# A change to a kernel

A Trainium2 kernel in raw Bass. Each change is traced through the code before it is run; then its result is given, and at the end why.

## The inputs

The reference program's inputs, by name, type and shape:

~~~text
x: float32 [8, 64, 512]
ctx_768: float32 [8, 1601, 384]
L0_xattn_Wq: float32 [512, 512]
L0_xattn_bq: float32 [512]
L0_xattn_Wk: float32 [384, 512]
L0_xattn_bk: float32 [512]
L0_xattn_Wv: float32 [384, 512]
L0_xattn_bv: float32 [512]
L0_xattn_Wo: float32 [512, 512]
L0_xattn_bo: float32 [512]
L0_attn_Wq: float32 [512, 512]
L0_attn_Wkv: float32 [512, 128]
L0_attn_Wk: float32 [128, 512]
L0_attn_Wv: float32 [128, 0]
L0_attn_Wo: float32 [512, 512]
L0_attn_q_g: float32 [32]
L0_attn_k_g: float32 [32]
L0_ffn_router_w: float32 [512, 8]
L0_ffn_router_b: float32 [8]
L0_ffn_w1: float32 [8, 512, 2048]
L0_ffn_b1: float32 [8, 2048]
L0_ffn_w2: float32 [8, 2048, 512]
L0_ffn_b2: float32 [8, 512]
~~~

## The kernel

This version passes the check below. Parts that the changes do not touch are left out, as marked.

~~~python
from contextlib import ExitStack
import concourse.bass as bass
from concourse import mybir
ALU = mybir.AluOpType
ACT = mybir.ActivationFunctionType
AX = mybir.AxisListType
F32 = mybir.dt.float32
F32R = mybir.dt.float32r
U32 = mybir.dt.uint32
I32 = mybir.dt.int32
P = 128
BANK = 512
LN_EPS = 1e-5
def kernel_body(nc, x, ctx_t, wq, bq_t, wk, bk_t, wv, bv_t, wo, bo, router_w, router_b,
                                w1, b1_t, w2, b2, out):
    B, NQ, D = x.shape
    DC, NK = ctx_t.shape[1:]
    T = B * NQ
    TT = T // P
    KD = D // P
    KC = DC // P
    HEADS, HD = 16, D // 16
# ... lines 23 to 26 left out
    E, _, HID = w1.shape
# ... lines 28 to 30 left out
    CHUNKS = len(CHUNK_TILES)
# ... lines 32 to 38 left out
    HALF = P // 2
# ... lines 40 to 48 left out
    HG = HID // (4 * P)
    HT = HID // P
# ... lines 51 to 57 stand in the diff
    BT = len(ROWS)
    MOST = -(-T // BLOCK)
    assert TT == D // P
    MAX_BLOCKS = (TOP_K * T + E * (BLOCK - 1)) // BLOCK + 1
    TABLE = MAX_BLOCKS + 1
    GROUP = 16
    ENDS = 3
# ... lines 65 to 67 left out
    xn_dram = nc.dram_tensor("xn_scratch", (T, D), F32, kind="Internal").ap()
    out_flat = out.rearrange("b q d -> (b q) d")
    x_rows = x.rearrange("b q d -> (b q) d").rearrange("(t p) d -> p t d", p=P)
    out_rows = out.rearrange("b q d -> (b q) d").rearrange("(t p) d -> p t d", p=P)
    ctx_view = ctx_t.rearrange("b (c p) n -> b p c n", p=P)
    with ExitStack() as stack:
        def sb(name, shape, dt, where=stack):
            return where.enter_context(nc.sbuf_tensor(name, shape, dt))
        def sem(name):
            return stack.enter_context(nc.semaphore(name))
        ps = stack.enter_context(nc.psum_tensor("ps", [P, 8, BANK], F32))
# ... lines 79 to 167 left out
        sel = place("sel", [P, TT, BLOCK], F32R, moe)
        xg_raw = place("xg_raw", [P, BT, D], F32, moe)
        xg_mix = place("xg_mix", [P, KD, 2, BLOCK], F32R, moe)
        pad_to(LOW, "moe_pad", moe)
        acc = place("acc", [P, TT, D], F32, moe)
# ... lines 173 to 180 left out
        y_gated = place("y_gated", [P, BT, D], F32, moe)
# ... lines 182 to 184 left out
        past = place("past", [P, TABLE, TABLE], F32, moe)
        past_n = place("past_n", [P, TABLE, TABLE], F32, moe)
# ... lines 187 to 194 left out
        before = place("before", [P, P], F32, moe)
        slot_no = place("slot_no", [P, BLOCK], F32, moe)
        b1_cur = sb("b1_cur", [P, 1, HT], F32, moe)
        token_no = sb("token_no", [P, TT], F32, moe)
        gates_e = sb("gates_e", [P, E, TT, 2], F32R, moe)
        who = sb("who", [P, 1, TT, 4], F32R, moe)
        from_end = sb("from_end", [P, TT], F32, moe)
        others = sb("others", [P, TT, E], F32, moe)
        idx_next = sb("idx_next", [P, BT], U32, moe)
        idx_cur = sb("idx_cur", [P, BT], U32, moe)
        gate_next = sb("gate_next", [P, BT], F32, moe)
        gate_cur = sb("gate_cur", [P, BT], F32, moe)
        key_raw = sb("key_raw", [P, 1, TT], F32, moe)
        key_wrap = sb("key_wrap", [P, 1, TT], F32, moe)
        key_cur = sb("key_cur", [P, 1, TT], F32, moe)
# ... lines 210 to 224 left out
        block_no = sb("block_no", [P, TABLE], F32, moe)
        count_sb = sb("count_sb", [P, E], F32, moe)
        rank_e = sb("rank_e", [P, E, TT], F32, moe)
# ... lines 228 to 233 left out
        base = sb("base", [P, TABLE], F32, moe)
        left = sb("left", [P, TABLE], F32, moe)
        left2 = sb("left2", [P, TABLE], F32, moe)
        order = sb("order", [P, TABLE], F32, moe)
        two_more = sb("two_more", [P, TABLE], F32, moe)
        owner_held = sb("owner_held", [P, TABLE], F32, moe)
        base_unordered = sb("base_unordered", [P, TABLE], F32, moe)
        limits = sb("limits", [P, ENDS], F32, moe)
        table_f = sb("table_f", [P, TABLE + ENDS], F32, moe)
        table = sb("table", [P, TABLE + ENDS], I32, moe)
# ... lines 244 to 277 left out
        gates_ready, gates_turned, gates_high, gates_split = sem("gates_ready"), sem("gates_turned"), sem("gates_high"), sem("gates_split")
# ... lines 279 to 285 stand in the diff
        b1_set, gate_set, key_set, sel_ready = sem("b1_set"), sem("gate_set"), sem("key_set"), sem("sel_ready")
        xg_high, xg_low = sem("xg_high"), sem("xg_low")
# ... lines 288 to 290 left out
        y_taken = [sem(f"y_taken{i}") for i in range(BT)]
# ... lines 292 to 302 left out
        PIECES = 2
# ... lines 304 to 324 left out
        HIDDEN_AHEAD = 2
# ... lines 326 to 333 stand in the diff
            return PIECES * (HG * b + group) + piece + 1
# ... lines 335 to 342 stand in the diff
            return pe.matmul(acc_ap, a_lo, b_hi, start=False, stop=stop)
        block = stack.enter_context(nc.Block())
        @block.sync
        def _(sp):
# ... lines 347 to 406 left out
            sp.dma_start(acc[:], x_rows).then_inc(x1_loaded, 16)
            sp.dma_start(bo_bc[:], bo.rearrange("(o n) -> o n", o=1).broadcast_to([P, D])).then_inc(bo_loaded, 16)
            sp.dma_start(rw_raw[:], router_w.rearrange("(k p) e -> p k e", p=P)).then_inc(small_loaded, 16)
            sp.dma_start(rb_bc[:], router_b.rearrange("(o n) -> o n", o=1).broadcast_to([P, E])).then_inc(small_loaded, 16)
# ... lines 411 to 414 left out
            def load_w1(e, g, slot):
                cols = slice(g * BANK, (g + 1) * BANK)
                src = w1_view[e, :, :, cols] if isinstance(e, int) else \
                    w1_view[bass.ds(e, 1), :, :, cols].rearrange("o p k h -> (o p) k h")
                sp.dma_start(w_raw[slot][:, 0], src).then_inc(w1_loaded[slot], 16)
            def load_w2(e, g, slot):
                src = w2_view[e, g] if isinstance(e, int) else \
                    w2_view[bass.ds(e, 1), g].rearrange("o p j d -> (o p) j d")
                sp.dma_start(w_raw[slot][:, 1], src).then_inc(w2_loaded[slot], 16)
            load_w1(0, 0, 0)
            load_w2(0, 0, 0)
            sp.wait_ge(pv_taken, B + 1)
            load_w1(0, 1, 1)
# ... lines 428 to 444 stand in the diff
            nc.gpsimd.memset(ident[:], 0.0).then_inc(zeroed, 1)
# ... lines 446 to 464 left out
            def split_ctx(job_plus_1, c, loaded, free=None):
# ... lines 466 to 473 left out
                nc.gpsimd.tensor_tensor(ctx_lo[slot][:, :, 0:n], ctx_raw[slot][:, :, 0:n],
                                        ctx_hi[slot][:, :, 0:n].bitcast(F32), ALU.subtract).then_inc(ctx_split, 1)
            def place_queries(b, g):
                for half in range(2):
                    for quad in range(HPG):
                        rows, cols = slice(HD * quad, HD * (quad + 1)), slice(NQ * (quad % 2), NQ * (quad % 2 + 1))
# ... lines 480 to 543 left out
            nc.gpsimd.tensor_tensor(b2_mix[CROSS_LANES, :], b2_sb[:], b2_mix[HIGH_LANES, :].bitcast(F32),
                                    ALU.subtract).then_inc(b2_split, 1)
# ... lines 546 to 551 left out
            nc.gpsimd.tensor_tensor(rw_lo[:], rw_raw[:], rw_hi[:].bitcast(F32), ALU.subtract).then_inc(rw_split, 1)
# ... lines 553 to 562 left out
            nc.gpsimd.iota(limits[:], pattern=[[GROUP, ENDS]], base=GROUP, channel_multiplier=0,
                           allow_small_or_imprecise_dtypes=True).then_inc(rows_cleared, 1)
            nc.gpsimd.memset(two_more[:], 2.0).then_inc(rows_cleared, 1)
            nc.gpsimd.memset(gate_next[:], 0.0).then_inc(rows_cleared, 1)
            nc.gpsimd.memset(idx_next[:].bitcast(F32), 0.0).then_inc(rows_cleared, 1)
            nc.gpsimd.memset(h_sum[:, :, P:BLOCK], 0.0).then_inc(rows_cleared, 1)
            pool.wait_ge(numbers_ready, 6)
# ... lines 570 to 613 stand in the diff
                nc.scalar.activation(warmed[:, i:i + 1], ones[:, 0:1], fn)
# ... lines 615 to 619 left out
            for i in range(2):
                ks = slice(i * KD // 2, (i + 1) * KD // 2)
                nc.scalar.copy(wq_hi[:, ks, :], wq_raw[:, ks, :]).then_inc(wq_high, 1)
# ... lines 623 to 627 left out
            def proj_high_part(unit, n, bank):
                kind, a, c = unit
                act.wait_ge(proj_ready, n + 1)
                if kind == "keys":
                    m = KEYS_EVEN[c]
                    for i in range(2):
                        rows = slice(i * HALF, (i + 1) * HALF)
# ... lines 635 to 673 left out
            def step(b, s, before, last=False):
                act.wait_ge(negmax_ready, STEPS * b + s + 1)
                w = KEY0[FULL]
                nc.scalar.activation(probs[:, 0:w].rearrange("p (c k) -> p c k", c=FULL),
                                     ps[:, SCORE_BANK:SCORE_BANK + FULL, 0:KEYS[0]], ACT.Exp,
                                     bias=negmax[:, 0:1], accum_out=rowsum[:, 0:1]).then_inc(exp_done, 1)
                nc.scalar.activation(probs[:, w:NK], ps[:, SCORE_BANK + FULL, 0:KEYS[FULL]], ACT.Exp,
                                     bias=negmax[:, 0:1], accum_out=rowsum[:, 1:2]).then_inc(exp_done, 1)
                has_job = not (last and s >= CHUNKS)
                if has_job:
                    job_high(b, s, range(EARLY))
                for c in range(CHUNKS):
                    act.wait_ge(pt_ready, CHUNKS * (STEPS * b + s) + c + 1)
                    n = CHUNK_TILES[c]
                    nc.scalar.copy(pt_mix[:, TILE0[c]:TILE0[c] + n, 0, :],
                                   ps[:, SCORE_BANK + c, 0:n * P].rearrange("p (t r) -> p t r", t=n)
                                   ).then_inc(pt_high, 1)
                if last and s == CHUNKS - 1:
                    act.wait_ge(scaled, B - 1)
                    context_high(slice(0, TILES_BEFORE * P))
                if has_job:
                    job_high(b, s, range(EARLY, UNITS[s % CHUNKS]))
                if last and s == CHUNKS:
                    act.wait_ge(wo_loaded, 16)
                    nc.scalar.copy(wo_hi[:], wo_raw[:]).then_inc(wo_high, 1)
# ... lines 699 to 714 left out
            def w1_high_piece(group, piece, b=0):
                slot = group % 2
                if piece == 0:
                    act.wait_ge(w1_loaded[slot], 16 * (HG // 2 * b + group // 2 + 1))
                nc.scalar.copy(w_hi[slot][:, 0, piece_of(piece), :], w_raw[slot][:, 0, piece_of(piece), :]
                               ).then_inc(w1_high, 1)
            def w2_high_piece(group, piece, b=0):
                slot = group % 2
                if piece == 0:
                    act.wait_ge(w2_loaded[slot], 16 * (HG // 2 * b + group // 2 + 1))
# ... lines 725 to 746 left out
            for lanes in (HIGH_LANES, CROSS_LANES):
# ... lines 748 to 758 stand in the diff
                                     bias=b1_cur[:, 0, c:c + 1]).then_inc(h_parted, 1)
# ... lines 760 to 762 left out
            def weight_high(b, c):
                g, i = c // 4, c % 4
                if i < 2:
# ... lines 766 to 810 stand in the diff
        @block.vector
        def _(dve):
            steps = [0]
            def step(ins):
                steps[0] += 1
                ins.then_inc(vector_step, 1)
                dve.wait_ge(vector_step, steps[0])
# ... lines 818 to 823 left out
            def normalised(src, dst, tiles, n):
# ... lines 825 to 831 left out
                for t in tiles:
                    nc.vector.tensor_scalar(dst[:, t, :], src[:, t, :], mv[:, t, 0:1], rstd[:, t:t + 1],
                                            ALU.subtract, ALU.mult).then_inc(xn_ready, 1)
# ... lines 835 to 865 left out
            def proj_low_part(unit, n, bank):
                kind, a, c = unit
                dve.wait_ge(proj_high, n + 1)
                if kind == "keys":
                    m = KEYS_EVEN[c]
                    cols = slice(KEY0[c], KEY0[c] + m)
                    for i in range(2):
                        rows, other = slice(i * HALF, (i + 1) * HALF), slice((1 - i) * HALF, (2 - i) * HALF)
# ... lines 874 to 1042 left out
            nc.vector.tensor_scalar(negtop[:], top[:, :, 0], -1.0, None, ALU.mult).then_inc(negtop_ready, 1)
# ... lines 1044 to 1053 left out
            nc.vector.scalar_tensor_tensor(out=others[:], in0=keep[:], scalar=1.0,
                                           in1=from_end[:].rearrange("p (t o) -> p t o", o=1).broadcast_to([P, TT, E]),
                                           op0=ALU.subtract, op1=ALU.mult).then_inc(vector_step, 1)
# ... lines 1057 to 1063 left out
            nc.vector.tensor_tensor(gates[:], egk[:], ginv[:].rearrange("p (t o) -> p t o", o=1).broadcast_to([P, TT, E]),
                                    ALU.mult).then_inc(gates_ready, 1)
            dve.wait_ge(gates_ready, 1)
            by_expert = gates[:].rearrange("p t e -> p e t")
            step(nc.vector.tensor_copy(gates_e[:, :, :, 0], by_expert))
            nc.vector.tensor_tensor(gates_e[:, :, :, 1], by_expert, gates_e[:, :, :, 0].bitcast(F32), ALU.subtract)
            dve.wait_ge(numbers_ready, 7)
# ... lines 1071 to 1081 stand in the diff
                dve.wait_ge(key_set, 3 * b + 2)
# ... lines 1083 to 1111 stand in the diff
            def sum_hidden(b, c, n):
                dve.wait_ge(h_parted, HT * b + c + 1)
                nc.vector.tensor_tensor(h_sum[:, c % 4, 0:n], ps[:, hidden_bank(c), 0:n], h_part[:, c % 2, 0:n],
                                        ALU.add).then_inc(h_summed, 1)
            def relu_low(b, c, n):
                dve.wait_ge(h_high, HT * b + c + 1)
                nc.vector.scalar_tensor_tensor(out=h_mix[:, c % 4, 1, 0:n], in0=h_sum[:, c % 4, 0:n], scalar=0.0,
                                               in1=h_mix[:, c % 4, 0, 0:n].bitcast(F32), op0=ALU.max,
                                               op1=ALU.subtract).then_inc(h_split, 1)
# ... lines 1121 to 1126 left out
            def sum_outputs(b, n):
                for m in range(KD):
                    dve.wait_ge(y_product, KD * b + m + 1)
                    nc.vector.tensor_reduce(yt[:, m, 0:n], ps[:, m, 0:2 * BLOCK].rearrange("p (i s) -> p s i", i=2)[:, 0:n, :],
                                            AX.X, ALU.add).then_inc(y_summed, 1)
            dve.wait_ge(rows_cleared, 5)
# ... lines 1133 to 1139 stand in the diff
                                    ALU.subtract).then_inc(gates_split, 1)
# ... lines 1141 to 1143 left out
            step(nc.vector.tensor_scalar(count_sb[:, 0:1], count_sb[:, 0:1], float(WIDE), 0.0, ALU.subtract, ALU.max))
            step(nc.vector.tensor_scalar(some[:], count, 0.0, None, ALU.is_gt))
# ... lines 1146 to 1152 left out
            by_block = lambda v: v.rearrange("p (b o) -> p b o", o=1)
            by_other = lambda v: v.rearrange("p (o e) -> p o e", o=1)
            experts_wide, blocks_wide = [P, TABLE, E], [P, TABLE, TABLE]
# ... lines 1156 to 1162 left out
            nc.vector.tensor_scalar(owner_held[:], owner[:], float(E - 1), None, ALU.min)
            nc.vector.tensor_scalar(left2[:], owner[:], 0.0, float(WIDE), ALU.is_equal, ALU.mult)
            step(nc.vector.tensor_tensor(is_past, by_block(owner[:]).broadcast_to(experts_wide),
                                         by_other(expert_no[:]).broadcast_to(experts_wide), ALU.is_equal))
            step(nc.vector.tensor_tensor(is_past_n, is_past, by_other(count).broadcast_to(experts_wide), ALU.mult))
            step(nc.vector.tensor_reduce(left[:], is_past_n, AX.X, ALU.add))
            nc.vector.scalar_tensor_tensor(out=base_unordered[:], in0=start2[:], scalar=float(BLOCK), in1=left2[:],
# ... lines 1170 to 1233 stand in the diff
        def _(pe):
# ... lines 1235 to 1249 left out
            def project(unit, n, bank):
                kind, a, c = unit
                for k in range(KC):
# ... lines 1253 to 1256 left out
                    else:
                        chunk = max(i for i in range(CHUNKS) if TILE0[i] <= a)
                        slot, r, w = chunk % 2, rows_of(a), D // 2
                        keys = slice((a - TILE0[chunk]) * P, (a - TILE0[chunk]) * P + r)
# ... lines 1261 to 1294 left out
            def output_projection(t, ks=range(KD)):
                pe.wait_ge(ot_early, GROUPS)
                for k in ks:
# ... lines 1298 to 1300 left out
                    rows = slice(t * P, (t + 1) * P)
# ... lines 1302 to 1305 left out
            def step(b, s, before, last_batch=False):
                g, n = s // 2, STEPS * b + s
                if s % 2 == 0:
                    pe.wait_ge(qbd_ready, GROUPS * b + g + 1)
                    pe.wait_ge(proj_split, key_units_done(b, g))
                for c in range(CHUNKS):
                    if before is not None:
                        pe.wait_ge(pt_split, CHUNKS * (n - 1) + c + 1)
                    m = KEYS_EVEN[c]
                    cols = slice(KEY0[c], KEY0[c] + m)
                    pe.matmul(ps[:, SCORE_BANK + c, 0:m], qbd_hi[:, s, :], k_mix[:, s, cols], start=True, stop=False)
                    pe.matmul(ps[:, SCORE_BANK + c, 0:m], qbd_lo[:, s, :], k_mix[:, s, cols], start=False,
                              stop=True).then_inc(scores_ready, 1)
                if before is not None:
                    context(*before)
                has_job = not (last_batch and s >= CHUNKS)
                if has_job:
                    run_job(b, s, range(EARLY))
                if last_batch and s >= STEPS - 2:
                    output_projection(s - (STEPS - 2), (2, 3))
                elif last_batch and s >= CHUNKS:
                    pe.wait_ge(proj_split, LAST_UNITS)
                    unread(6, 6, qbd_hi[:, s, :], k_mix[:, s, 0:BANK])
                for c in range(CHUNKS):
                    if c == 0 or c == FULL:
                        pe.wait_ge(exp_done, 2 * n + (1 if c == 0 else 2))
                    for i in range(CHUNK_TILES[c]):
                        r = rows_of(TILE0[c] + i)
                        key = KEY0[c] + i * P
                        last = pe.transpose(ps[0:r, SCORE_BANK + c, i * P:(i + 1) * P], probs[:, key:key + r], ident[:])
                    last.then_inc(pt_ready, 1)
                if last_batch and s == STEPS - 1:
                    output_projection(2, (0,))
                elif last_batch and s > CHUNKS:
                    output_projection(s - CHUNKS - 1, (0, 1))
                elif last_batch and s == CHUNKS:
                    unread(5, 6, qbd_hi[:, s, :], k_mix[:, s, 0:BANK])
                if has_job:
                    run_job(b, s, range(EARLY, UNITS[s % CHUNKS]))
# ... lines 1345 to 1401 left out
            pe.wait_ge(gates_ready, 1)
# ... lines 1403 to 1425 stand in the diff
                pe.matmul(both, hi, mix[:, :, 0:n], start=first, stop=False)
                return pe.matmul(high, lo, mix[:, 0, 0:n], start=False, stop=end)
            def hidden(b, c, n):
# ... lines 1429 to 1431 left out
                for k in range(KD):
                    if i == 0:
                        pe.wait_ge(w1_split, pieces_done(b, g, k // PIECE))
# ... lines 1435 to 1439 left out
            def outputs_by_rows(b, c):
                g, i = c // 4, c % 4
                pe.wait_ge(w2_split, pieces_done(b, g, i // PIECE))
                pe.wait_ge(h_split, HT * b + c + 1)
                if c == 0:
                    pe.wait_ge(y_summed, KD * b + KD)
                    pe.wait_ge(y_taken[0], y_taken_by(b))
# ... lines 1447 to 1450 left out
            def outputs(b, c, n):
                g, i = c // 4, c % 4
                pe.wait_ge(w2_split, pieces_done(b, g, i // PIECE))
                pe.wait_ge(h_split, HT * b + c + 1)
                for m in range(KD):
                    if c == 0:
                        pe.wait_ge(y_summed, KD * b + m + 1)
                        if m < BT:
                            pe.wait_ge(y_taken[m], y_taken_by(b))
                    cols = slice(m * P, (m + 1) * P)
                    last = doubled(m, w_hi[g % 2][:, 1, i, cols], w_lo[g % 2][:, 1, i, cols], h_mix[:, c % 4, :, :],
                                   c == 0, c == HT - 1, n)
# ... lines 1463 to 1469 stand in the diff
                        last = pe.transpose(ps[0:rows, u, m * P:(m + 1) * P], yt[:, m, u * P:u * P + rows], ident[:])
                    last.then_inc(y_turned, 1)
            pe.wait_ge(sel_ready, 1)
            for half in range(2):
                for k in range(2):
                    d = slice((2 * half + k) * P, (2 * half + k + 1) * P)
                    for t in range(TT):
                        last = pe.matmul(ps[:, 4 + half, k * BLOCK:k * BLOCK + WIDE], xn[:, t, d],
                                         sel[:, t, 0:WIDE].bitcast(F32),
# ... lines 1479 to 1482 left out
            for t in range(TT):
                pe.matmul(ps[:, t, :], gates_mix[:, t * P:(t + 1) * P], b2_mix[:], start=True,
# ... lines 1485 to 1503 stand in the diff
                        outputs_by_rows(b, c)
                hidden(b + 1, 0, ahead)
                if n > P:
                    turn_outputs(b, n)
                else:
# ... lines 1509 to 1516 stand in the diff
_INS = ["x", "ctx_t", "wq", "bq_t", "wk", "bk_t", "wv", "bv_t", "wo", "bo", "router_w", "router_b",
# ... lines 1518 to 1548 left out
~~~

## The check

Each version is built for the chip and then run in the instruction-level simulator with its race detector on. The run must end, and the outputs must be finite and agree with the reference within bounds. A version can fail by a data race, a semaphore race, a deadlock, NaN or inf, wrong values, a read of memory that it has not written, or a refusal by the build. The simulator fills memory that was never written with NaN and refuses most reads of bytes that still belong to an earlier tile.

## Change 1, to the kernel above

~~~diff
--- before.py
+++ after.py
@@ -51,7 +51,7 @@
     HIGH_LANES, CROSS_LANES, LOW_LANES = slice(0, E), slice(32, 32 + E), slice(64, 64 + E)
     LANES = 64 + E
     TOP_K = 2
-    REST = P // 4
+    REST = 3 * P // 4
     BLOCK = P + REST
     WIDE = P + P // 4
     ROWS = (P, REST)
@@ -279,7 +279,7 @@
         lanes_cleared, b2_high, b2_split, b2_product = sem("lanes_cleared"), sem("b2_high"), sem("b2_split"), sem("b2_product")
         counts_product, table_ready, keep_ready = sem("counts_product"), sem("table_ready"), sem("keep_ready")
         ranks_product = sem("ranks_product")
-        xn_stored, rows_moved = sem("xn_stored"), sem("rows_moved")
+        xn_stored, rows_moved = sem("xn_stored"), [sem(f"rows_moved{u}") for u in range(BT)]
         idx_product, idx_ready, xg_turned = sem("idx_product"), sem("idx_ready"), sem("xg_turned")
         rows_cleared = sem("rows_cleared")
         w1_high, w1_split, w2_high, w2_split = sem("w1_high"), sem("w1_split"), sem("w2_high"), sem("w2_split")
@@ -326,8 +326,8 @@
         FOUND = slice(480, 480 + 4 * BT)
         def rows_of(t):
             return P if t < KT - 1 else KLAST
-        def rows_moved_by(b):
-            return 64 * b + 64
+        def rows_moved_by(b, u):
+            return 32 * b + (48 if u == 0 else 16)
         def y_taken_by(b):
             return 1 + b
         def pieces_done(b, group, piece):
@@ -335,8 +335,11 @@
         def piece_of(piece):
             return slice(PIECE * piece, PIECE * (piece + 1))
         def ends_loaded(engine):
-            return [engine.value_load(table[0:1, TABLE + i:TABLE + i + 1], min_val=1, max_val=MAX_BLOCKS)
+            engine.wait_ge(table_ready, 1)
+            return [engine.value_load(table[0:1, TABLE + i:TABLE + i + 1], min_val=1 + i // 2, max_val=MAX_BLOCKS)
                     for i in range(ENDS)]
+        def parts(n):
+            return [(u, min(P, n - u * P)) for u in range(BT) if n > u * P]
         def three_pass(pe, acc_ap, a_hi, a_lo, b_hi, b_lo, start, stop):
             pe.matmul(acc_ap, a_hi, b_hi, start=start, stop=False)
             pe.matmul(acc_ap, a_hi, b_lo, start=False, stop=False)
@@ -428,17 +431,22 @@
             load_w2(0, 1, 1)
             sp.wait_ge(xn_ready, 2 * TT)
             sp.dma_start(xn_dram.rearrange("(t p) d -> p t d", p=P), xn[:]).then_inc(xn_stored, 16)
-            sp.wait_ge(table_ready, 1)
+            def refill(b, g, owner_next):
+                sp.wait_ge(w1_split, pieces_done(b, g, PIECES - 1))
+                load_w1(owner_next, (g + 2) % HG, g % 2)
+                sp.wait_ge(w2_split, pieces_done(b, g, PIECES - 1))
+                load_w2(owner_next, (g + 2) % HG, g % 2)
+            for g in range(HG - 2):
+                refill(0, g, 0)
             blocks = ends_loaded(sp)[2]
-            with sp.Fori(0, blocks) as b:
+            second = sp.value_load(table[0:1, 1:2], min_val=0, max_val=E - 1)
+            for g in range(HG - 2, HG):
+                refill(0, g, second)
+            with sp.Fori(1, blocks) as b:
                 expert = sp.value_load(table[0:1, bass.ds(b, 1)], min_val=0, max_val=E - 1)
                 expert_next = sp.value_load(table[0:1, bass.ds(b + 1, 1)], min_val=0, max_val=E - 1)
                 for g in range(HG):
-                    owner_next = expert if g + 2 < HG else expert_next
-                    sp.wait_ge(w1_split, pieces_done(b, g, PIECES - 1))
-                    load_w1(owner_next, (g + 2) % HG, g % 2)
-                    sp.wait_ge(w2_split, pieces_done(b, g, PIECES - 1))
-                    load_w2(owner_next, (g + 2) % HG, g % 2)
+                    refill(b, g, expert if g + 2 < HG else expert_next)
             sp.wait_ge(xn_stored, 16)
         @block.gpsimd
         def _(pool):
@@ -570,44 +578,51 @@
             for i in (0, 3):
                 last = nc.gpsimd.tensor_copy(who[:, 0, :, i], token_no[:])
             last.then_inc(numbers_ready, 1)
-            def gather_rows(b, moved):
+            def gather_rows(b, moved, n):
                 pool.wait_ge(xn_stored, 16)
                 pool.wait_ge(idx_ready, b + 1)
-                pool.reg_add(moved, moved, 32)
-                for u in range(BT):
-                    nc.gpsimd.indirect_dma_start(xg_raw[0:ROWS[u], u, :], None, xn_dram,
-                                                 bass.IndirectOffsetOnAxis(idx_next[0:ROWS[u], u:u + 1], 0),
-                                                 bounds_check=T - 1).then_inc(rows_moved, 16)
-            def add_rows(b, moved, all_moved):
+                for u, rows in parts(n):
+                    pool.reg_add(moved[u], moved[u], 16)
+                    nc.gpsimd.indirect_dma_start(xg_raw[0:rows, u, :], None, xn_dram,
+                                                 bass.IndirectOffsetOnAxis(idx_next[0:rows, u:u + 1], 0),
+                                                 bounds_check=T - 1).then_inc(rows_moved[u], 16)
+            def add_rows(b, moved, n):
                 pool.wait_ge(gate_set, b + 1)
-                pool.wait_ge(rows_moved, moved)
-                for u in range(BT):
+                for u, rows in parts(n):
+                    pool.wait_ge(rows_moved[u], moved[u])
                     pool.wait_ge(y_taken[u], y_taken_by(b + 1))
-                    if u == 0:
-                        pool.reg_add(all_moved, all_moved, 64)
-                    else:
-                        pool.reg_add(moved, moved, 32)
-                    nc.gpsimd.indirect_dma_start(out_flat, bass.IndirectOffsetOnAxis(idx_cur[0:ROWS[u], u:u + 1], 0),
-                                                 y_gated[0:ROWS[u], u, :], None, bounds_check=T - 1, compute_op=ALU.add).then_inc(rows_moved, 16)
+                    pool.reg_add(moved[u], moved[u], 16)
+                    nc.gpsimd.indirect_dma_start(out_flat, bass.IndirectOffsetOnAxis(idx_cur[0:rows, u:u + 1], 0),
+                                                 y_gated[0:rows, u, :], None, bounds_check=T - 1, compute_op=ALU.add).then_inc(rows_moved[u], 16)
             pool.wait_ge(xn_ready, 2 * TT)
-            nc.gpsimd.dma_start(out_rows, acc[:]).then_inc(rows_moved, 16)
+            nc.gpsimd.dma_start(out_rows, acc[:]).then_inc(rows_moved[0], 16)
             nc.gpsimd.memset(gates_mix[:].bitcast(F32), 0.0).then_inc(lanes_cleared, 1)
-            pool.wait_ge(rows_moved, 16)
+            pool.wait_ge(rows_moved[0], 16)
             pool.wait_ge(y_summed, TT)
-            nc.gpsimd.dma_start(out_rows, acc[:], accum_op=ALU.add).then_inc(rows_moved, 16)
-            pool.wait_ge(table_ready, 1)
-            blocks = ends_loaded(pool)[2]
-            moved, all_moved = pool.alloc_register("moved"), pool.alloc_register("all_moved")
-            pool.reg_mov(moved, 32)
-            pool.reg_mov(all_moved, 32)
-            with pool.Fori(0, blocks) as b:
+            nc.gpsimd.dma_start(out_rows, acc[:], accum_op=ALU.add).then_inc(rows_moved[0], 16)
+            moved = [pool.alloc_register(f"moved{u}") for u in range(BT)]
+            pool.reg_mov(moved[0], 32)
+            pool.reg_mov(moved[1], 0)
+            def block_rows(b, n, ahead):
                 pool.wait_ge(xg_turned, 2 * b + 2)
-                gather_rows(b + 1, moved)
-                add_rows(b, moved, all_moved)
+                gather_rows(b + 1, moved, ahead)
+                add_rows(b, moved, n)
+            large_end, wide_end, blocks = ends_loaded(pool)
+            block_rows(0, WIDE, BLOCK)
+            with pool.If(large_end > 1):
+                with pool.Fori(1, large_end) as b:
+                    block_rows(b, BLOCK, BLOCK)
+            with pool.If(wide_end > large_end):
+                with pool.Fori(large_end, wide_end) as b:
+                    block_rows(b, WIDE, WIDE)
+            with pool.If(blocks > wide_end):
+                with pool.Fori(wide_end, blocks) as b:
+                    block_rows(b, P, P)
             for i in range(2):
                 pool.wait_ge(w1_loaded[i], 16 * (HG // 2 * blocks + 1))
                 pool.wait_ge(w2_loaded[i], 16 * (HG // 2 * blocks + 1))
-            pool.wait_ge(rows_moved, all_moved)
+            for u in range(BT):
+                pool.wait_ge(rows_moved[u], moved[u])
         @block.scalar
         def _(act):
             def warm(fn, i):
@@ -748,11 +763,12 @@
                 nc.scalar.copy(gates_mix[lanes, :], ps[0:E, 3, :]).then_inc(gates_high, 1)
             for piece in range(PIECES):
                 w1_high_piece(1, piece)
-            def gathered_high(b):
+            def gathered_high(b, n):
                 for half in range(2):
                     act.wait_ge(xg_turned, 2 * b + half + 1)
-                    nc.scalar.copy(xg_mix[:, 2 * half:2 * half + 2, 0, :],
-                                   ps[:, 4 + half, 0:2 * BLOCK].rearrange("p (k s) -> p k s", k=2)).then_inc(xg_high, 1)
+                    nc.scalar.copy(xg_mix[:, 2 * half:2 * half + 2, 0, 0:n],
+                                   ps[:, 4 + half, 0:2 * BLOCK].rearrange("p (k s) -> p k s", k=2)[:, :, 0:n]
+                                   ).then_inc(xg_high, 1)
             def low_term(b, c, n):
                 act.wait_ge(h_ready, HT * b + c + 1)
                 nc.scalar.activation(h_part[:, c % 2, 0:n], ps[:, hidden_bank(c), BLOCK:BLOCK + n], ACT.Identity,
@@ -766,45 +782,54 @@
                     w1_high_piece(g + 1, i, b)
                 else:
                     w2_high_piece(g + 1, i - 2, b)
-            def gate_rows(b):
+            def gate_rows(b, n):
                 act.wait_ge(gate_set, b + 1)
-                act.wait_ge(rows_moved, rows_moved_by(b))
-                for u in range(BT):
+                for u, rows in parts(n):
+                    act.wait_ge(rows_moved[u], rows_moved_by(b, u))
                     act.wait_ge(y_turned, BT * b + u + 1)
-                    nc.scalar.activation(y_gated[0:ROWS[u], u, :], ps[0:ROWS[u], u, :], ACT.Identity,
-                                         scale=gate_cur[0:ROWS[u], u:u + 1]).then_inc(y_taken[u], 1)
+                    nc.scalar.activation(y_gated[0:rows, u, :], ps[0:rows, u, :], ACT.Identity,
+                                         scale=gate_cur[0:rows, u:u + 1]).then_inc(y_taken[u], 1)
+                if n <= P:
+                    act.sem_inc(y_taken[1], 1)
             def take_bias_product(t):
                 act.wait_ge(b2_product, t + 1)
                 nc.scalar.copy(acc[:, t, :], ps[:, t, :]).then_inc(y_summed, 1)
-            gathered_high(0)
-            act.wait_ge(rows_moved, 16)
+            gathered_high(0, WIDE)
+            act.wait_ge(rows_moved[0], 16)
             act.wait_ge(b1_set, 1)
             for c in range(HIDDEN_AHEAD):
                 take_bias_product(2 * c)
                 low_term(0, c, WIDE)
                 take_bias_product(2 * c + 1)
                 relu_high(0, c, WIDE)
-            def block_high(b, n, ahead):
+            def block_high(b, n, ahead, ends=None):
                 for c in range(HIDDEN_AHEAD, HT):
                     low_term(b, c, n)
                     if c == HT - 1:
                         relu_high(b, c, n)
-                        gathered_high(b + 1)
+                        gathered_high(b + 1, ahead)
                     weight_high(b, c)
                     if c < HT - 1:
                         relu_high(b, c, n)
+                    if ends is not None and c == 9:
+                        ends.extend(ends_loaded(act))
                 act.wait_ge(b1_set, b + 2)
                 low_term(b + 1, 0, ahead)
                 weight_high(b + 1, 0)
                 relu_high(b + 1, 0, ahead)
-                gate_rows(b)
+                gate_rows(b, n)
                 low_term(b + 1, 1, ahead)
                 weight_high(b + 1, 1)
                 relu_high(b + 1, 1, ahead)
-            act.wait_ge(table_ready, 1)
-            wide_end, large_end, blocks = ends_loaded(act)
-            with act.Fori(0, wide_end) as b:
-                block_high(b, WIDE, BLOCK)
+            ends = []
+            block_high(0, WIDE, BLOCK, ends)
+            large_end, wide_end, blocks = ends
+            with act.If(large_end > 1):
+                with act.Fori(1, large_end) as b:
+                    block_high(b, BLOCK, BLOCK)
+            with act.If(wide_end > large_end):
+                with act.Fori(large_end, wide_end) as b:
+                    block_high(b, WIDE, WIDE)
             with act.If(blocks > wide_end):
                 with act.Fori(wide_end, blocks) as b:
                     block_high(b, P, P)
@@ -1071,11 +1096,10 @@
             dve.wait_ge(ranks_product, 1)
             step(nc.vector.tensor_tensor(rank_e[:], ps[:, 4, 0:TT * E].rearrange("p (t e) -> p e t", t=TT),
                                          others[:].rearrange("p t e -> p e t"), ALU.add))
-            def select(b, ranks, first_rank, gates_of, most=None):
+            def select(b, ranks, first_rank, gates_of, n):
                 nc.vector.scalar_tensor_tensor(out=who[:, 0, :, 1:3],
                                                in0=ranks.rearrange("p o (t i) -> p (o t) i", i=1).broadcast_to([P, TT, 2]),
-                                               scalar=first_rank if most is None else most, in1=gates_of.bitcast(F32),
-                                               op0=ALU.is_ge if most is None else ALU.is_lt, op1=ALU.mult)
+                                               scalar=first_rank, in1=gates_of.bitcast(F32), op0=ALU.is_ge, op1=ALU.mult)
                 nc.vector.tensor_scalar(key_raw[:], ranks, first_rank, None, ALU.subtract).then_inc(key_set, 1)
                 dve.wait_ge(key_set, 3 * b + 1)
                 nc.vector.tensor_scalar(key_wrap[:], key_raw[:], 0.0, float(T), ALU.is_lt, ALU.mult).then_inc(key_set, 1)
@@ -1083,29 +1107,28 @@
                 nc.vector.tensor_tensor(key_cur[:], key_raw[:], key_wrap[:], ALU.add).then_inc(key_set, 1)
                 dve.wait_ge(key_set, 3 * b + 3)
                 for t in range(TT):
-                    last = nc.vector.tensor_scalar(sel[:, t, :], slot_no[:], key_cur[:, 0, t:t + 1], None, ALU.is_equal)
+                    last = nc.vector.tensor_scalar(sel[:, t, 0:n], slot_no[:, 0:n], key_cur[:, 0, t:t + 1], None, ALU.is_equal)
                 last.then_inc(sel_ready, 1)
-            def take_rows(b):
+            def take_rows(b, size):
                 dve.wait_ge(idx_product, b + 1)
-                for u in range(BT):
-                    n = ROWS[u]
+                for u, n in parts(size):
                     found = ps[0:n, 5, FOUND].rearrange("p (u i) -> p u i", i=4)[:, u:u + 1, :]
                     nc.vector.tensor_copy(idx_next[0:n, u:u + 1], found[:, :, 0])
                     last = nc.vector.tensor_reduce(gate_next[0:n, u:u + 1], found[:, :, 1:3], AX.X, ALU.add)
                 last.then_inc(idx_ready, 1)
-            def rows_in_use(b):
+            def rows_in_use(b, n):
                 dve.wait_ge(idx_ready, b + 1)
-                for u in range(BT):
+                for u, _ in parts(n):
                     dve.wait_ge(y_taken[u], y_taken_by(b))
-                dve.wait_ge(rows_moved, 64 * b + 32)
+                    dve.wait_ge(rows_moved[u], rows_moved_by(b, u) - 16)
                 nc.vector.tensor_copy(idx_cur[:], idx_next[:])
                 nc.vector.tensor_copy(gate_cur[:], gate_next[:]).then_inc(gate_set, 1)
-            def gathered_low(b):
+            def gathered_low(b, n):
                 for half in range(2):
                     dve.wait_ge(xg_high, 2 * b + half + 1)
-                    nc.vector.tensor_tensor(xg_mix[:, 2 * half:2 * half + 2, 1, :],
-                                            ps[:, 4 + half, 0:2 * BLOCK].rearrange("p (k s) -> p k s", k=2),
-                                            xg_mix[:, 2 * half:2 * half + 2, 0, :].bitcast(F32), ALU.subtract
+                    nc.vector.tensor_tensor(xg_mix[:, 2 * half:2 * half + 2, 1, 0:n],
+                                            ps[:, 4 + half, 0:2 * BLOCK].rearrange("p (k s) -> p k s", k=2)[:, :, 0:n],
+                                            xg_mix[:, 2 * half:2 * half + 2, 0, 0:n].bitcast(F32), ALU.subtract
                                             ).then_inc(xg_low, 1)
             def take_bias(expert):
                 nc.vector.tensor_copy(b1_cur[:], b1_sb[:, expert, :]).then_inc(b1_set, 1)
@@ -1133,7 +1156,7 @@
             dve.sem_inc(h_summed, HIDDEN_AHEAD)
             for u in range(BT):
                 dve.sem_inc(y_taken[u], 1)
-            select(0, rank_e[:, 0:1, :], 0.0, gates_e[:, 0, :, :], most=float(WIDE))
+            select(0, rank_e[:, 0:1, :], 0.0, gates_e[:, 0, :, :], WIDE)
             w1_low_piece(0, 1)
             dve.wait_ge(gates_high, 2)
             nc.vector.tensor_tensor(gates_mix[LOW_LANES, :], ps[0:E, 3, :], gates_mix[HIGH_LANES, :].bitcast(F32),
@@ -1170,64 +1193,79 @@
                                            op0=ALU.mult, op1=ALU.add)
             step(nc.vector.scalar_tensor_tensor(out=start[:], in0=start2[:], scalar=float(-BLOCK), in1=left[:],
                                                 op0=ALU.mult, op1=ALU.add))
-            step(nc.vector.scalar_tensor_tensor(out=order[:], in0=start[:], scalar=0.0, in1=two_more[:],
-                                                op0=ALU.is_le, op1=ALU.add))
-            nc.vector.tensor_scalar(left[:], start[:], float(P), -2.0, ALU.is_gt, ALU.mult)
-            step(nc.vector.scalar_tensor_tensor(out=left2[:], in0=start[:], scalar=float(2 * T), in1=order[:],
-                                                op0=ALU.is_gt, op1=ALU.add))
-            step(nc.vector.tensor_tensor(order[:], left2[:], left[:], ALU.add))
-            step(nc.vector.scalar_tensor_tensor(out=left[:], in0=order[:], scalar=float(GROUP), in1=block_no[:],
-                                                op0=ALU.mult, op1=ALU.add))
             keys = left[:]
-            step(nc.vector.tensor_tensor(past[:], by_other(keys).broadcast_to(blocks_wide),
-                                         by_block(keys).broadcast_to(blocks_wide), ALU.is_le))
-            step(nc.vector.tensor_reduce(order[:], past[:], AX.X, ALU.add))
-            step(nc.vector.tensor_tensor(past[:], by_other(order[:]).broadcast_to(blocks_wide),
-                                         by_block(block_no[:]).broadcast_to(blocks_wide), ALU.is_equal))
-            step(nc.vector.tensor_tensor(past_n[:], past[:], by_other(owner_held[:]).broadcast_to(blocks_wide), ALU.mult))
-            step(nc.vector.tensor_reduce(table_f[:, 0:TABLE], past_n[:], AX.X, ALU.add))
-            ends = past_n[:, 0:ENDS, :]
-            step(nc.vector.tensor_tensor(ends, by_other(keys).broadcast_to([P, ENDS, TABLE]),
-                                         by_block(limits[:]).broadcast_to([P, ENDS, TABLE]), ALU.is_lt))
-            step(nc.vector.tensor_reduce(start2[:, 0:ENDS], ends, AX.X, ALU.add))
-            step(nc.vector.tensor_scalar(table_f[:, TABLE:TABLE + ENDS], start2[:, 0:ENDS], 1.0, None, ALU.add))
-            nc.vector.tensor_copy(table[:], table_f[:]).then_inc(table_ready, 1)
-            step(nc.vector.tensor_tensor(past_n[:], past[:], by_other(base_unordered[:]).broadcast_to(blocks_wide), ALU.mult))
-            step(nc.vector.tensor_reduce(base[:], past_n[:], AX.X, ALU.add))
+            def order_blocks():
+                step(nc.vector.scalar_tensor_tensor(out=order[:], in0=start[:], scalar=0.0, in1=two_more[:],
+                                                    op0=ALU.is_le, op1=ALU.add))
+                nc.vector.tensor_scalar(left[:], start[:], float(P), -1.0, ALU.is_gt, ALU.mult)
+                step(nc.vector.tensor_scalar(left2[:], start[:], float(WIDE), -1.0, ALU.is_gt, ALU.mult))
+                step(nc.vector.tensor_tensor(left[:], left[:], left2[:], ALU.add))
+                step(nc.vector.tensor_tensor(order[:], order[:], left[:], ALU.add))
+                step(nc.vector.scalar_tensor_tensor(out=left[:], in0=order[:], scalar=float(GROUP), in1=block_no[:],
+                                                    op0=ALU.mult, op1=ALU.add))
+                step(nc.vector.tensor_tensor(past[:], by_other(keys).broadcast_to(blocks_wide),
+                                             by_block(keys).broadcast_to(blocks_wide), ALU.is_le))
+                step(nc.vector.tensor_reduce(order[:], past[:], AX.X, ALU.add))
+            def list_blocks():
+                step(nc.vector.tensor_tensor(past[:], by_other(order[:]).broadcast_to(blocks_wide),
+                                             by_block(block_no[:]).broadcast_to(blocks_wide), ALU.is_equal))
+                step(nc.vector.tensor_tensor(past_n[:], past[:], by_other(owner_held[:]).broadcast_to(blocks_wide), ALU.mult))
+                step(nc.vector.tensor_reduce(table_f[:, 0:TABLE], past_n[:], AX.X, ALU.add))
+                ends = past_n[:, 0:ENDS, :]
+                step(nc.vector.tensor_tensor(ends, by_other(keys).broadcast_to([P, ENDS, TABLE]),
+                                             by_block(limits[:]).broadcast_to([P, ENDS, TABLE]), ALU.is_lt))
+                step(nc.vector.tensor_reduce(start2[:, 0:ENDS], ends, AX.X, ALU.add))
+                step(nc.vector.tensor_scalar(table_f[:, TABLE:TABLE + ENDS], start2[:, 0:ENDS], 1.0, None, ALU.add))
+                step(nc.vector.tensor_tensor(past_n[:], past[:], by_other(base_unordered[:]).broadcast_to(blocks_wide), ALU.mult))
+                step(nc.vector.tensor_reduce(base[:], past_n[:], AX.X, ALU.add))
+                nc.vector.tensor_copy(table[:], table_f[:]).then_inc(table_ready, 1)
             take_bias(slice(0, 1))
-            gathered_low(0)
+            gathered_low(0, WIDE)
             for piece in range(PIECES):
                 w2_low_piece(0, piece)
-            take_rows(0)
-            dve.wait_ge(table_ready, 1)
-            wide_end, large_end, blocks = ends_loaded(dve)
-            def block_low(b, n):
-                expert_next = dve.value_load(table[0:1, bass.ds(b + 1, 1)], min_val=0, max_val=E - 1)
+            def block_low(b, n, ahead, ends=None):
+                if ends is None:
+                    expert_next = dve.value_load(table[0:1, bass.ds(b + 1, 1)], min_val=0, max_val=E - 1)
                 for c in range(HT):
                     sum_hidden(b, c, n)
                     if c == HT - 1:
                         relu_low(b, c, n)
-                        gathered_low(b + 1)
+                        gathered_low(b + 1, ahead)
                     weight_low(b, c)
                     if c < HT - 1:
                         relu_low(b, c, n)
+                    if ends is not None and c == 0:
+                        order_blocks()
+                    if ends is not None and c == 1:
+                        take_rows(b, n)
+                        list_blocks()
                     if c == 3:
+                        if ends is not None:
+                            ends.extend(ends_loaded(dve))
+                            expert_next = dve.value_load(table[0:1, 1:2], min_val=0, max_val=E - 1)
                         select(b + 1, rank_e[:, bass.ds(expert_next, 1), :], base[:, bass.ds(b + 1, 1)],
-                               gates_e[:, bass.ds(expert_next, 1), :, :].rearrange("p o t i -> p (o t) i"))
+                               gates_e[:, bass.ds(expert_next, 1), :, :].rearrange("p o t i -> p (o t) i"), ahead)
                     if c == 7:
-                        rows_in_use(b)
+                        rows_in_use(b, n)
                         dve.wait_ge(gate_set, b + 1)
-                        take_rows(b + 1)
+                        take_rows(b + 1, ahead)
                 take_bias(bass.ds(expert_next, 1))
                 if n > P:
                     sum_outputs(b, n)
                 else:
                     dve.sem_inc(y_summed, KD)
-            with dve.Fori(0, wide_end) as b:
-                block_low(b, WIDE)
+            ends = []
+            block_low(0, WIDE, BLOCK, ends)
+            large_end, wide_end, blocks = ends
+            with dve.If(large_end > 1):
+                with dve.Fori(1, large_end) as b:
+                    block_low(b, BLOCK, BLOCK)
+            with dve.If(wide_end > large_end):
+                with dve.Fori(large_end, wide_end) as b:
+                    block_low(b, WIDE, WIDE)
             with dve.If(blocks > wide_end):
                 with dve.Fori(wide_end, blocks) as b:
-                    block_low(b, P)
+                    block_low(b, P, P)
             for c in range(HIDDEN_AHEAD):
                 sum_hidden(blocks, c, P)
         @block.tensor
@@ -1403,23 +1441,22 @@
             for t in range(TT):
                 last = pe.transpose(ps[0:E, 3, t * P:(t + 1) * P], gates[:, t, :], ident[:])
             last.then_inc(gates_turned, 1)
-            def find_rows(b):
+            def find_rows(b, n):
                 pe.wait_ge(sel_ready, b + 1)
-                for u in range(BT):
+                for u, rows in parts(n):
                     for t in range(TT):
-                        last = pe.matmul(ps[0:ROWS[u], 5, FOUND.start + 4 * u:FOUND.start + 4 * u + 4],
-                                         sel[:, t, u * P:u * P + ROWS[u]], who[:, 0, t, :], start=(t == 0), stop=(t == TT - 1))
+                        last = pe.matmul(ps[0:rows, 5, FOUND.start + 4 * u:FOUND.start + 4 * u + 4],
+                                         sel[:, t, u * P:u * P + rows], who[:, 0, t, :], start=(t == 0), stop=(t == TT - 1))
                 last.then_inc(idx_product, 1)
-            def turn_rows(b, moved):
-                pe.wait_ge(rows_moved, moved)
-                for u in range(BT):
-                    n = ROWS[u]
+            def turn_rows(b, size):
+                for u, n in parts(size):
+                    pe.wait_ge(rows_moved[u], rows_moved_by(b - 1, u))
                     for half in range(2):
                         for k in range(2):
                             d = slice((2 * half + k) * P, (2 * half + k + 1) * P)
                             last = pe.transpose(ps[:, 4 + half, k * BLOCK + u * P:k * BLOCK + u * P + n],
                                                 xg_raw[0:n, u, d], ident[0:n, 0:n])
-                        if u == BT - 1:
+                        if (u + 1) * P >= size:
                             last.then_inc(xg_turned, 1)
             def doubled(bank, hi, lo, mix, first, end, n):
                 both, high = ps[:, bank, 0:2 * BLOCK].rearrange("p (i s) -> p i s", i=2)[:, :, 0:n], ps[:, bank, 0:n]
@@ -1463,7 +1500,7 @@
                     if c == HT - 1:
                         last.then_inc(y_product, 1)
             def turn_outputs(b, n):
-                for u, rows in enumerate((P, n - P)):
+                for u, rows in parts(n):
                     for m in range(KD):
                         if u == 0:
                             pe.wait_ge(y_summed, KD * (b + 1) + m + 1)
@@ -1485,19 +1522,19 @@
                           stop=True).then_inc(b2_product, 1)
             for c in range(HIDDEN_AHEAD):
                 hidden(0, c, WIDE)
-            find_rows(0)
-            pe.wait_ge(table_ready, 1)
-            wide_end, large_end, blocks = ends_loaded(pe)
-            def block(b, n, ahead):
+            find_rows(0, WIDE)
+            def block(b, n, ahead, ends=None):
                 for c in range(HT):
                     if c + HIDDEN_AHEAD < HT:
                         hidden(b, c + HIDDEN_AHEAD, n)
                     if c == 4:
                         pe.wait_ge(y_taken[1], y_taken_by(b))
-                        find_rows(b + 1)
+                        find_rows(b + 1, ahead)
+                    if ends is not None and c == 9:
+                        ends.extend(ends_loaded(pe))
                     if c == HT - 3:
                         pe.wait_ge(y_taken[0], y_taken_by(b))
-                        turn_rows(b + 1, rows_moved_by(b))
+                        turn_rows(b + 1, ahead)
                     if n > P:
                         outputs(b, c, n)
                     else:
@@ -1509,8 +1546,15 @@
                     pe.wait_ge(y_product, KD * (b + 1))
                     pe.sem_inc(y_turned, BT)
                 hidden(b + 1, 1, ahead)
-            with pe.Fori(0, wide_end) as b:
-                block(b, WIDE, BLOCK)
+            ends = []
+            block(0, WIDE, BLOCK, ends)
+            large_end, wide_end, blocks = ends
+            with pe.If(large_end > 1):
+                with pe.Fori(1, large_end) as b:
+                    block(b, BLOCK, BLOCK)
+            with pe.If(wide_end > large_end):
+                with pe.Fori(large_end, wide_end) as b:
+                    block(b, WIDE, WIDE)
             with pe.If(blocks > wide_end):
                 with pe.Fori(wide_end, blocks) as b:
                     block(b, P, P)
~~~

### Trace

1. The hunks, in order.
 - `REST` 32 to 96: `BLOCK` 160 to 224, `WIDE` stays 160, `ROWS` (128, 96).
 - `rows_moved`: one semaphore becomes two, one per row part `u`; `rows_moved_by(b, u)`; `ends_loaded` now waits `table_ready`; new `parts(n)`.
 - sync: block 0 peeled, `refill`, `second`.
 - gpsimd: `gather_rows`/`add_rows` by part, registers `moved[0..1]`, a peeled block 0, and loops for large, wide and small.
 - scalar: widths in `gathered_high`, `gate_rows(b, n)`, a `sem_inc` of `y_taken[1]`, peeled block 0.
 - vector: `select`, `take_rows`, `rows_in_use`, `gathered_low` take a width; `order_blocks`/`list_blocks` move into block 0.
 - tensor: `find_rows`, `turn_rows`, `turn_outputs` by part; ends loaded at c = 9.

2. Shapes. The code uses four d-tiles (`2 * half + k`) and `TT == D // P`, so D = 512 and T = 512. PSUM: `k * BLOCK + u * P + n` ends at 224 + 128 + 96 = 448, and `FOUND` covers 480 to 488, both inside 512. `hidden` high and low terms end at 448. `ident[0:96, 0:96]` is inside 128. The SBUF total cannot be formed, since many placements are left out.

3. Does block 0 read unwritten `sel` columns? `select(0, ..., WIDE)` writes 0:160. The initial product reads `sel[:, t, 0:WIDE]`, and `find_rows(0, WIDE)` reads 0:128 and 128:160. Covered. `gathered_high(0, WIDE)` reads 160 of each 224 columns, which that product wrote. Closed.

4. Table order. The key class is 2 + (start<=0) - (start>P) - (start>WIDE): large 0, wide 1, small 2, empty 3. `limits` are 16, 32, 48, so the three ends come out as large_end, wide_end and blocks, which is the order unpacked. Ranks use `is_le` and so begin at 1; entry 0 stays free for the peeled block 0, and the `+ 1.0` on the ends accounts for it. Widths: a large block is followed by any class with `ahead` = BLOCK, a wide one by wide or small with `ahead` = WIDE. Every successor is no wider than `ahead`.

5. Deadlock through the moved table? DVE takes `take_rows(0)` at c = 1, waiting `idx_product` 1 from `find_rows(0, WIDE)`, issued before PE's block 0. `table_ready` follows at c = 1. PE's `find_rows(1)` at c = 4 needs `sel_ready` 2, set at DVE's c = 3, after the table. Sync's first two refills need only splits. Pool's `ends_loaded` waits `table_ready` alone. No cycle appears.

6. Counts on `rows_moved[0]`: 16 and 32 from the two dense writes, then per block +16 gather and +16 add. After gather(b+1) it is 32b + 48, after add(b) 32b + 64. `rows_moved_by(b, 0)` = 32b + 48 matches. For `u = 1`: 32b + 16 after the gather, 32b + 32 after the add; `rows_moved_by(b, 1)` matches. `turn_rows(b + 1)` uses index b: 48 and 16 at b = 0. Correct.

7. Can a wait be met by other increments? The accumulating dense DMA and gather(1) both use `rows_moved[0]`. DVE's `rows_in_use(0)` waits 32 and only then lets `take_rows(1)` raise `idx_ready` to 2, for which `gather_rows(1)` waits. The 32 therefore precedes gather(1). The same holds for later b at 32b + 32. `add_rows` waits `moved[u]` before adding. Closed for the semaphores.

8. `y_taken[1]` in small blocks: ACT issues `act.sem_inc(y_taken[1], 1)`, so PE's `y_taken_by(b)` at c = 4 still counts up by one per block. `y_gated[:, 1]` is not written by small blocks. `y_turned` still gets BT per small block. Counts agree.

9. The transition into the first small block, say b, after a wide or large block (block 0 always is one). Pool in block b-1 runs gather(b), then `add_rows(b - 1, moved, n)` with both parts. The second add reads `idx_cur[0:rows, 1:2]` and raises `rows_moved[1]` to 32b. Who waits for that 32b before `idx_cur` is rewritten?
 DVE in block b, c = 7, calls `rows_in_use(b, P)`. `for u, _ in parts(n)` gives only u = 0: it waits `y_taken[0]` and `rows_moved[0]` at 32b + 32. Then `nc.vector.tensor_copy(idx_cur[:], idx_next[:])` writes both columns. The old line `dve.wait_ge(rows_moved, 64 * b + 32)` counted both adds.

10. Is there an indirect order? Waiters on `rows_moved[1]`: PE in `turn_rows(b + 1, P)` has only u = 0; ACT's `gate_rows(b - 1)` waits 32(b-1) + 16, before the add; ACT's `gate_rows(b, P)` has only u = 0; Pool waits it again only at the kernel's end. Pool's issue of the u = 1 add comes after `y_taken[1]`, and its next signal to DVE could only be gather(b+1), which itself waits for `idx_ready` b + 2, raised after `rows_in_use(b)`. The u = 0 add is issued first, so its completion says nothing of the u = 1 add. The Trainium skill's DMA page says the ordering an author has is the completion semaphore, even on one queue. The column-1 read and the DVE write are unordered.

11. `gate_cur[:]` by contrast: ACT reads column 1 in `gate_rows(b - 1)`, before `low_term(b, 1)`, and DVE has waited `h_parted` for that term by c = 7. The ScalarE queue is strict FIFO, so that one closes.

12. The output in DRAM is accumulated into by both blocks as well. `add_rows(b, moved, P)` waits `gate_set` b + 1 and `rows_moved[0]`, then accumulates into `out_flat`. Block b-1's `u = 1` accumulate counts on `rows_moved[1]`, and with `TOP_K = 2` two experts can share a token row. The skill's DMA page warns that an accumulate beside another access of the same bytes loses a write unless the earlier semaphore is waited for. Between two wide blocks this is met: `rows_in_use` then waits `u = 1` too, and Pool waits `gate_set`.

13. Is a small block reached? There are 1024 assignments spread over E experts, and any expert's leftover of at most 128 rows makes one. Only a split in which no block falls in that class would avoid it. The routing is not printed, but such a split is unlikely.

14. Weighing. Widths, tables, counts and start-up close. The fault is the DVE overwrite of `idx_cur[:, 1]` unordered with the last `u = 1` indirect add, at the first small block. In time the DMA often finishes before c = 7, so values could well come out right, but nothing orders the accesses. The forecast is a data race.

Verdict before the run: it fails with a data race (chance of passing: 14 in 100).

### Result

The version failed with a data race.

~~~text
RaceCondition: Single-core race (core 0)
WRITE(idx_cur) without proper synchronization with prior op READ(idx_cur) that updates rows_moved1 to 160, but this WRITE only waited on rows_moved1 >= 144.
Prior Instruction I-927 :  PL DMACopy out=[dt.float32@out_0_dram_set:[[512, 512], [1, 512]]] in=[dt.float32@y_gated_set+512:[[1024, 32], [1, 512]], dt.uint32@idx_cur_set+1:[[2, 32], [1, 1]], R[Pool_val_511_925]] queue=qPoolDynamic mode=Copy oob_is_err=True cce_op=AluOpType.add single_packet=False ant_dge_precooked=False  update:S[rows_moved1]+=16
Current Instruction I-4510 : DVE TensorCopy wait:S[rows_moved0]>=R[DVE_tmp_4507] out=[dt.uint32@idx_cur_set:[[2, 128], [1, 2]]] in=[dt.uint32@idx_next_set:[[2, 128], [1, 2]]] 
~~~

## Trying a fix

Step 9 found it: prior PL I-927 is block 4's `u = 1` add, raising `rows_moved1` to 160 (32 * 5); DVE I-4510's known 144 covers only the gather. A wait for `32 * wide_end` before the copy, reached through `gate_set`, also orders the accumulates of step 12.

~~~diff
--- before.py
+++ after.py
@@ -1122,4 +1122,6 @@
                     dve.wait_ge(y_taken[u], y_taken_by(b))
                     dve.wait_ge(rows_moved[u], rows_moved_by(b, u) - 16)
+                if n <= P:
+                    dve.wait_ge(rows_moved[1], 32 * wide_end)
                 nc.vector.tensor_copy(idx_cur[:], idx_next[:])
                 nc.vector.tensor_copy(gate_cur[:], gate_next[:]).then_inc(gate_set, 1)
~~~

The count of part 1 stops at `32 * wide_end`, so every small block can meet the wait, and no later increment disturbs it. At c = 7 the scalar engine already has the hidden sums it needs to finish `gate_rows(b - 1)`, so no cycle appears. The following `gate_set` also orders Pool's next add. Risks are the use of an outer register value inside the loop and a fault in small blocks that the stop hid. A pass is more likely than not. Chance of passing: 80 in 100.

The patched version passed the check.

The pass confirms that the added wait, ahead of both copies, orders the last `u = 1` add before the rewrite. It cures the fault, and through `gate_set` orders Pool's next accumulate too; that second effect had no test of its own, and the patched version was not run on a chip. It gives up the overlap of that add with the copies. Copying only column 0, with a Pool wait for `rows_moved[1]` to reach `moved[1]` ahead of the small loop, should also serve; that was not run.

## Why change 1 failed

The rule that decides it is that a DMA's completion semaphore is what orders a dependent access; it comes from the Trainium skill's DMA page. Before the change, `dve.wait_ge(rows_moved, 64 * b + 32)` counted both adds of the block before. On a chip the earlier block's add could scatter by the next block's indices if the copy came early; how often was not run.

The trace in hindsight. The forecast was right. Step 9 decided it and step 10 ruled out an indirect order; both hold. Step 13 guessed at routing that is not printed; the message bears it out: the add of block 4 has 32 rows in part 1, so that block is a WIDE one, and the DVE copy after it did not wait for that add, as in a small block. Step 5's "first two refills" rests on `HG`, which is `HID // (4 * P)` = 4.

In the patched version `add_rows(b, moved, P)` waits for `gate_set` b + 1, and DVE raises that only after its new wait on `rows_moved[1]`, so step 12's accumulates are ordered through it. Without an order the DMA page warns of lost additions.

To carry over. When one semaphore is split per part and its waits are narrowed to the parts in use, check that each write still made to the whole buffer touches only those parts, or is still ordered, directly or through other waits, after the last use of the others.
